# A change to a kernel

A Trainium2 kernel in raw Bass. Each change is traced through the code before it is run; then its result is given, and at the end why.

## The inputs

From the reference program:

~~~python
kernel_name = 'mk_early_fusion_embed_d1_tok_img512_r4_fb93b4'
~~~

The reference program's inputs, by name, type and shape:

~~~text
x: float32 [16, 1, 128, 128]
x_txt: int32 [16, 77]
mask_BS_f1_0: float32 [16, 77]
L0_tok_W1_w: float32 [128, 256]
L0_tok_W1_b: float32 [128]
L0_tok_W1_sw: float32 [128, 256]
L0_tok_W1_sb: float32 [128]
L0_tok_W2_w: float32 [128, 256]
L0_tok_W2_b: float32 [128]
L0_tok_W2_sw: float32 [128, 256]
L0_tok_W2_sb: float32 [128]
L0_tok_W3_w: float32 [128, 128]
L0_tok_W3_b: float32 [128]
L0_tok_eps_in1: float32 [256]
L0_tok_eps_out1: float32 [128]
L0_tok_eps_in2: float32 [256]
L0_tok_eps_out2: float32 [128]
L0_txt_item_emb: float32 [100001, 128]
L0_txt_pos_emb: float32 [200, 128]
L0_txt_Wq: float32 [4, 128, 128]
L0_txt_bq: float32 [4, 128]
L0_txt_Wk: float32 [4, 128, 128]
L0_txt_bk: float32 [4, 128]
L0_txt_Wv: float32 [4, 128, 128]
L0_txt_bv: float32 [4, 128]
L0_txt_Wo: float32 [4, 128, 128]
L0_txt_bo: float32 [4, 128]
L0_txt_ln1_g: float32 [4, 128]
L0_txt_ln1_b: float32 [4, 128]
L0_txt_ln2_g: float32 [4, 128]
L0_txt_ln2_b: float32 [4, 128]
L0_txt_W1: float32 [4, 128, 512]
L0_txt_b1: float32 [4, 512]
L0_txt_W2: float32 [4, 512, 128]
L0_txt_b2: float32 [4, 128]
L0_txt_lnf_g: float32 [128]
L0_txt_lnf_b: float32 [128]
L0_attn_w_qkv: float32 [384, 128]
L0_attn_b_qkv: float32 [384]
L0_attn_w_u: float32 [128, 128]
L0_attn_b_u: float32 [128]
L0_attn_w_out: float32 [128, 128]
L0_attn_b_out: float32 [128]
L0_ffn_gate_w: float32 [16, 128]
L0_ffn_expert_bias: float32 [16]
L0_ffn_shared_gate_up: float32 [256, 128]
L0_ffn_shared_down: float32 [128, 128]
L0_ffn_expert_gate_up: float32 [16, 256, 128]
L0_ffn_expert_down: float32 [16, 128, 128]
~~~

## The kernel

This version passes the check below. Parts that the changes do not touch are left out, as marked.

~~~python
from contextlib import ExitStack
import numpy as np
# ... lines 3 to 8 stand in the diff
ALU = mybir.AluOpType
ACT = mybir.ActivationFunctionType
AX = mybir.AxisListType
P = 128
D = 128
B = 16
NH, HD = 8, 16
VW = HD + 1
LAYERS = 4
S_IMG, S_TXT = 64, 77
S_ALL = S_IMG + S_TXT
K_JOINT = S_ALL // 2 + 1
IMG_TILES = B * S_IMG // P
TXT_TOKENS = B * S_TXT
TXT_TILES = -(-TXT_TOKENS // P)
TILES = IMG_TILES + TXT_TILES
LAST_ROWS = TXT_TOKENS - (TXT_TILES - 1) * P
COLS = TILES * P
T0 = IMG_TILES * P
FF = 4
E = 16
# ... lines 30 to 35 stand in the diff
EXP_CAP = 30.0
def groups_of(first, count):
    return [(t, min(4, first + count - t)) for t in range(first, first + count, 4)]
TXT_GROUPS = groups_of(IMG_TILES, TXT_TILES)
ALL_GROUPS = groups_of(0, TILES)
NG = len(TXT_GROUPS)
NA = len(ALL_GROUPS)
C_ID, C_CAUSAL, C_JOINT, C_MASKL, C_HEAD, C_POS = 0, 128, 205, 276, 353, 361
# ... lines 44 to 47 left out
V_ALL = 10
# ... lines 49 to 70 left out
def build(nc, a, out):
    ctx = ExitStack()
    with ctx:
        def sb(name, shape, dt=F32):
            return ctx.enter_context(nc.sbuf_tensor(name, shape, dt))
        def sem(name):
            return ctx.enter_context(nc.semaphore(name))
        const = sb("const", [P, C_ALL])
        ident = const[:, C_ID:C_ID + P]
# ... lines 80 to 86 left out
        eps_t = sb("eps_t", [P, TILES])
        half_t = sb("half_t", [P, TILES])
        x_tok = sb("x_tok", [P, TILES, D])
        x_norm = sb("x_norm", [P, TILES, D])
        hT = sb("hT", [P, COLS])
        qT = sb("qT", [P, COLS])
        kT = sb("kT", [P, COLS])
        uT = sb("uT", [P, COLS])
        ctxT = sb("ctxT", [P, COLS])
        stats = sb("stats", [P, TILES, 6])
        mv = sb("mv", [P, TILES, 2])
        wait_carrier = sb("wait_carrier", [1, 1])
# ... lines 99 to 105 stand in the diff
        pad_in = probsT[:].rearrange("p a b k -> p (a b k)")
# ... lines 107 to 149 stand in the diff
        s_txtin = sem("s_txtin")
# ... lines 151 to 157 stand in the diff
        s_masks = sem("s_masks")
        s_dve = sem("s_dve")
        s_act = sem("s_act")
        noise_ready = sem("noise_ready")
        tokw_ready = sem("tokw_ready")
        tok_psum = sem("tok_psum")
# ... lines 164 to 175 left out
        hT_sb = sem("hT_sb")
# ... lines 177 to 179 left out
        bias_added = sem("bias_added")
# ... lines 181 to 194 left out
        w2_psum = sem("w2_psum")
# ... lines 196 to 200 left out
        gates_sb = sem("gates_sb")
        gT_psum = sem("gT_psum")
        gT_sb = sem("gT_sb")
        g_psum, up_psum, gb_psum = sem("g_psum"), sem("up_psum"), sem("gb_psum")
        silu_sb = sem("silu_sb")
        su_sb = sem("su_sb")
        hg_sb = sem("hg_sb")
        d_psum = sem("d_psum")
        oT_sb = sem("oT_sb")
        oT_psum = sem("oT_psum")
        final_sb = sem("final_sb")
# ... lines 212 to 218 left out
        def joint_units():
            units = []
            for b in range(B):
                keys = kview(b % 2, K_JOINT)
                units.append(Unit(S_IMG, S_IMG, b * S_IMG, keys, v_joint[:, b], ident_bf[0:S_IMG, :],
                                  txt_mask[0:S_IMG, 0, 0:S_IMG], (b % 2) * S_IMG, b))
                units.append(Unit(S_TXT, K_JOINT, T0 + b * S_TXT, keys, v_joint[:, b], ident_bf[0:S_TXT, :],
                                  joint_mask[0:S_TXT, :], 2 * S_IMG + (b % 2) * S_TXT, b))
            return units
# ... lines 228 to 230 left out
        def attend_pe(pe, units, at, kexp_at):
            n = len(units)
            for i in range(n + 3):
                if i < n:
# ... lines 235 to 238 left out
                    for half in range(2):
                        s = 2 * (i % 2) + half
                        dst = ps[0:u.nq, s, 0:4 * u.nk]
# ... lines 242 to 248 left out
                if 0 <= i - 1 < n:
                    u, j = units[i - 1], i - 1
                    pe.wait_ge(probs_sb, at(j + 1))
                    if j >= 1:
                        pe.wait_ge(pTa_sb, at(j))
                    for h in range(NH):
                        if h == 4 and j >= 1:
                            pe.wait_ge(pTb_sb, at(j))
# ... lines 257 to 262 left out
                if 0 <= i - 2 < n:
                    u, j = units[i - 2], i - 2
                    pe.wait_ge(pTa_sb, at(j + 1))
                    if j >= 1:
                        pe.wait_ge(ctx_sb, at(j))
                    for h in range(NH):
                        if h == 4:
                            pe.wait_ge(pTb_sb, at(j + 1))
# ... lines 271 to 275 left out
                if i < n:
                    u = units[i]
                    pe.wait_ge(max_sb, at(i + 1))
# ... lines 279 to 284 left out
                            start=False, stop=True, skip_group_check=True)
                    last.then_inc(shifted_psum, 1)
                if 0 <= i - 3 < n:
                    u, j = units[i - 3], i - 3
                    pe.wait_ge(ctx_sb, at(j + 1))
                    if j % 4 == 0 and j >= 4:
# ... lines 291 to 297 stand in the diff
                    u, j = units[i - 1], i - 1
                    act.wait_ge(pTb_psum, at(j + 1))
                    if j >= 2:
                        act.wait_ge(o_psum, at(j - 1))
                    nc.scalar.activation(probsT[0:u.nk, j % 2, 1, 0:4 * u.nq], ps[0:u.nk, 5, 0:4 * u.nq],
                                         ACT.Copy).then_inc(pTb_sb, 1)
                if i < n:
                    u = units[i]
                    act.wait_ge(shifted_psum, at(i + 1))
                    if i >= 2:
                        act.wait_ge(pTb_psum, at(i - 1))
                    nc.scalar.activation(probs[0:u.nq, i % 2, :, 0:4 * u.nk], scores_at(i, u),
                                         ACT.Exp).then_inc(probs_sb, 1)
# ... lines 311 to 316 stand in the diff
                if i < n:
                    u = units[i]
                    dve.wait_ge(scores_psum, at(i + 1))
                    nc.vector.tensor_reduce(
                        neg_max[0:u.nq, i % 2, :].rearrange("p (a h) -> p a h", a=2),
                        scores_at(i, u).rearrange("p a (h k) -> p a h k", h=4),
                        AX.X, ALU.max, negate=True).then_inc(max_sb, 1)
                if 0 <= i - 1 < n:
                    u, j = units[i - 1], i - 1
                    dve.wait_ge(pTa_psum, at(j + 1))
                    if j >= 2:
                        dve.wait_ge(o_psum, at(j - 1))
                    nc.vector.tensor_copy(probsT[0:u.nk, j % 2, 0, 0:4 * u.nq],
                                          ps[0:u.nk, 4, 0:4 * u.nq]).then_inc(pTa_sb, 1)
                if 0 <= i - 2 < n:
                    u, j = units[i - 2], i - 2
                    dve.wait_ge(o_psum, at(j + 1))
                    o = ps[0:u.nq, 6, 0:NH * VW].rearrange("p (h w) -> p h w", h=NH)
                    nc.vector.reciprocal(r_den[0:u.nq, :], o[:, :, HD]).then_inc(rden_sb, 1)
                    dve.wait_ge(rden_sb, at(j + 1))
                    if j >= 2:
                        dve.wait_ge(c_psum, at(j - 1))
                    nc.vector.tensor_tensor(
                        ctx_sb_t[0:u.nq, j % 2, :].rearrange("p (h w) -> p h w", h=NH), o[:, :, 0:HD],
                        r_den[0:u.nq, :].unsqueeze(2).broadcast_to([u.nq, NH, HD]),
                        ALU.mult).then_inc(ctx_sb, 1)
        def spread_keys(slot, nk, parts):
            at, dst = 0, kview(slot, nk)
# ... lines 345 to 350 left out
        def norm_dve(dve, groups, at):
# ... lines 352 to 355 left out
            dve.wait_ge(ln_stats, at.norm())
# ... lines 357 to 361 left out
            for k, (t0, nt) in enumerate(groups):
                dve.wait_ge(ln_rstd, at(k + 1))
# ... lines 364 to 367 left out
        def norm_pool(pool, groups, at):
            for k, (t0, nt) in enumerate(groups):
                s = slice(t0, t0 + nt)
                pool.wait_ge(ln_mv, at(k + 1))
                nc.gpsimd.tensor_tensor(veps[:, s], mv[:, s, 1], eps_t[:, s], ALU.add).then_inc(ln_eps, 1)
                pool.wait_ge(ln_eps, at(k + 1))
                nc.gpsimd.tensor_tensor(rstd[:, s], veps[:, s], half_t[:, s], ALU.pow).then_inc(ln_rstd, 1)
# ... lines 375 to 385 left out
            return last
        def row_of(r, n, rows=P):
            return r[0:rows].unsqueeze(1).broadcast_to([rows, n, r.shape[1]])
        block = ctx.enter_context(nc.Block())
        @block.sync
        def _(sp):
            sp.dma_start(const[:], a["const"]).then_inc(s_const, 16)
            sp.dma_start(idx[:, 0:TXT_TILES - 1],
                         a["tokens"]).then_inc(s_txtin, 16)
            sp.dma_start(idx[0:LAST_ROWS, TXT_TILES - 1:TXT_TILES],
                         a["tokens_end"]).then_inc(s_txtin, 16)
            sp.dma_start(noise[:, 0:6], a["noise_cols"]).then_inc(s_tokin, 16)
            sp.dma_start(noise[:, 6:6 + 2 * D], a["noise_rows"].broadcast_to([P, 2 * D])).then_inc(s_tokin, 16)
            sp.dma_start(tok_w[:].rearrange("p m c o -> p (m c o)"), a["tok_w"]).then_inc(s_tokin, 16)
            sp.dma_start(tok_sw[:].rearrange("p m c o -> p (m c o)"), a["tok_sw"]).then_inc(s_tokin, 16)
            sp.dma_start(tok_w3[:], a["tok_w3"]).then_inc(s_tokin, 16)
            sp.dma_start(tok_b[:], a["tok_b"]).then_inc(s_tokin, 16)
            sp.dma_start(patches[:].rearrange("p c t -> p (c t)"), a["patches"]).then_inc(s_tokin, 16)
            sp.dma_start(jrow[:], a["jrow"].broadcast_to([P, JR_ALL])).then_inc(s_joint, 16)
            sp.dma_start(pad_in[PAD_ROW:PAD_ROW + 1, :], a["pad_row"]).then_inc(s_txtin, 16)
            sp.dma_start(pad_col[0:S_TXT, :], a["pad_col"]).then_inc(s_txtin, 16)
# ... lines 407 to 409 left out
            sp.dma_start(x_norm[0:LAST_ROWS, TILES - 1, :], a["pos"][n9:TXT_TOKENS, :]).then_inc(s_pos, 16)
            sp.dma_start(w_qkv_t[:], a["w_qkv"][0:P, :]).then_inc(s_wqkv, 16)
            sp.dma_start(vec[:], a["vec"][0:P, :]).then_inc(s_vec, 16)
            sp.dma_start(row[:], a["row"][0:1, :].broadcast_to([P, 3 * D])).then_inc(s_row, 16)
            sp.dma_start(w_o_t[:], a["w_o"][0:P, :]).then_inc(s_wo, 16)
            sp.dma_start(w_1_t[:], a["w_1"][0:P, :]).then_inc(s_w1, 16)
            sp.dma_start(w_2_t[:].rearrange("p f d -> p (f d)"), a["w_2"][0:P, :]).then_inc(s_w2, 16)
            with sp.Fori(1, LAYERS) as l:
                lo = l * P
                sp.wait_ge(v_psum, l * 4)
                sp.dma_start(w_qkv_t[:], a["w_qkv"][bass.ds(lo, P), :]).then_inc(s_wqkv, 16)
                sp.wait_ge(wo_psum, l * NG)
                sp.dma_start(w_o_t[:], a["w_o"][bass.ds(lo, P), :]).then_inc(s_wo, 16)
                sp.wait_ge(w1_psum, l * (NG * FF))
                sp.dma_start(w_1_t[:], a["w_1"][bass.ds(lo, P), :]).then_inc(s_w1, 16)
                sp.wait_ge(gelu_sb, l * (NG * FF))
                sp.dma_start(vec[:], a["vec"][bass.ds(lo, P), :]).then_inc(s_vec, 16)
                sp.wait_ge(bias_added, l * 2)
                sp.dma_start(row[:], a["row"][bass.ds(l, 1), :].broadcast_to([P, 3 * D])).then_inc(s_row, 16)
# ... lines 429 to 455 stand in the diff
                for b in range(B):
                    if b == 0:
                        pool.wait_ge(k_sb, l * NG + NG)
                    if b >= 2:
                        pool.wait_ge(scores_psum, l * B + (b - 1))
                    spread_keys(b % 2, S_TXT, [(T0 + b * S_TXT, S_TXT)])
                    if b == 3:
                        pool.wait_ge(xn_ready, l * (2 * NG) + NG)
                        pool.wait_ge(s_row, l * 16 + 16)
                        nc.gpsimd.tensor_tensor(x_tok[:, IMG_TILES:, :], x_tok[:, IMG_TILES:, :],
                                                row_of(row[:, R_BO:R_BO + D], TXT_TILES),
                                                ALU.add).then_inc(bias_added, 1)
                norm_pool(pool, TXT_GROUPS, lambda k: l * (2 * NG) + NG + k)
                pool.wait_ge(xn_ready, l * (2 * NG) + 2 * NG)
                nc.gpsimd.tensor_tensor(x_tok[:, IMG_TILES:, :], x_tok[:, IMG_TILES:, :],
                                        row_of(row[:, R_B2:R_B2 + D], TXT_TILES),
                                        ALU.add).then_inc(bias_added, 1)
            base = LAYERS * 2 * NG
            norm_pool(pool, TXT_GROUPS, lambda k: base + k)
            norm_pool(pool, ALL_GROUPS, lambda k: base + NG + k)
            for b in range(B):
                if b == 0:
                    pool.wait_ge(k_sb, LAYERS * NG + NA)
                if b >= 2:
                    pool.wait_ge(scores_psum, LAYERS * B + 2 * (b - 1))
                spread_keys(b % 2, K_JOINT, [(b * S_IMG, S_IMG), (T0 + b * S_TXT, K_JOINT - S_IMG)])
                if b == 3:
                    pool.wait_ge(xn_ready, base + NG + NA)
# ... lines 484 to 497 stand in the diff
            act.wait_ge(s_act, 2)
            nc.scalar.activation(noise_root[:], noise_abs[:], ACT.Sqrt).then_inc(noise_ready, 1)
            for c in range(2):
                act.wait_ge(tok_min, c + 1)
                nc.scalar.activation(gelu_t[:, 0, 2 * c, :], gelu_t[:, 0, 2 * c + 1, :],
                                     ACT.Exp).then_inc(tok_exp, 1)
            def text_ctx(g):
                w = 4 * S_TXT
                nc.scalar.activation(ctxT[:, T0 + g * w:T0 + (g + 1) * w], ps[:, 7, 0:w],
                                     ACT.Copy).then_inc(ctxT_sb, 1)
            def joint_ctx(g):
                wi, wt = 2 * S_IMG, 2 * S_TXT
                nc.scalar.activation(ctxT[:, g * wi:(g + 1) * wi], ps[:, 7, 0:wi], ACT.Copy)
                nc.scalar.activation(ctxT[:, T0 + g * wt:T0 + (g + 1) * wt], ps[:, 7, wi:wi + wt],
                                     ACT.Copy).then_inc(ctxT_sb, 1)
            def norm_out(groups, at, banks, gain, shift):
                for k, (t0, nt) in enumerate(groups):
                    act.wait_ge(xT_psum, at(k + 1))
                    dst, src = hT[:, t0 * P:(t0 + nt) * P], ps[:, banks[k], 0:nt * P]
                    if gain is None:
                        ins = nc.scalar.activation(dst, src, ACT.Copy)
                    else:
                        ins = nc.scalar.activation(dst, src, ACT.Identity, bias=shift, scale=gain)
                    ins.then_inc(hT_sb, 1)
            with act.Fori(0, LAYERS) as l:
# ... lines 523 to 525 left out
                for g, (t0, nt) in enumerate(TXT_GROUPS):
                    act.wait_ge(k_psum, l * NG + (g + 1))
                    nc.scalar.activation(kT[:, t0 * P:(t0 + nt) * P], ps[:, (6, 7, 0)[g], 0:nt * P],
                                         ACT.Identity, bias=vec[:, V_BK:V_BK + 1]).then_inc(k_sb, 1)
# ... lines 530 to 532 left out
                for g, (t0, nt) in enumerate(TXT_GROUPS):
                    if g == 2:
                        act.wait_ge(w2_psum, l * NG + 1)
                    for f in range(FF):
                        j = g * FF + f
                        act.wait_ge(w1_psum, l * (NG * FF) + (j + 1))
                        nc.scalar.activation(gelu_t[:, g % 2, f, 0:nt * P], ps[:, (6, 7, 0, 1, 2)[j % 5], 0:nt * P],
                                             ACT.Gelu, bias=vec[:, V_BF + f:V_BF + f + 1]).then_inc(gelu_sb, 1)
            base = LAYERS * 2 * NG
            act.wait_ge(s_joint, 48)
            norm_out(ALL_GROUPS, lambda k: base + k, (0, 1, 2, 3, 4), None, None)
            for g, (t0, nt) in enumerate(ALL_GROUPS):
                act.wait_ge(k_psum, LAYERS * NG + g + 1)
                nc.scalar.activation(kT[:, t0 * P:(t0 + nt) * P], ps[:, 6, 0:nt * P], ACT.Identity,
                                     bias=jvec[:, JV_BK:JV_BK + 1]).then_inc(k_sb, 1)
# ... lines 548 to 576 stand in the diff
            pe.wait_ge(s_const, 16)
            for c in range(2):
                for m in range(2):
                    for h in range(2):
                        last = nc.tensor.matmul(ps[:, 2 * m + c, :], tok_w[:, m, h, :],
# ... lines 582 to 590 left out
            with pe.Fori(0, LAYERS) as l:
                norm_pe(pe, TXT_GROUPS, lambda k: l * (2 * NG) + k, (0, 1, 2))
                pe.wait_ge(s_wqkv, l * 16 + 16)
                for g, (t0, nt) in enumerate(TXT_GROUPS):
                    pe.wait_ge(hT_sb, l * (2 * NG) + (g + 1))
# ... lines 596 to 632 left out
                def ffn_out(g):
# ... lines 634 to 640 left out
                    last.then_inc(w2_psum, 1)
# ... lines 642 to 649 left out
            base = LAYERS * 2 * NG
            norm_pe(pe, ALL_GROUPS, lambda k: base + NG + k, (0, 1, 2, 3, 4))
            pe.wait_ge(s_joint, 48)
            for g, (t0, nt) in enumerate(ALL_GROUPS):
                pe.wait_ge(hT_sb, base + g + 1)
# ... lines 655 to 670 left out
            pe.wait_ge(q_sb, LAYERS * NG + NA)
            pe.wait_ge(k_sb, LAYERS * NG + NA)
            pe.wait_ge(u_sb, NA)
            pe.wait_ge(v_sb, LAYERS * 4 + 4)
            attend_pe(pe, joint_units(), Passed(LAYERS), lambda k: LAYERS * B + k)
            for g, (t0, nt) in enumerate(ALL_GROUPS):
# ... lines 677 to 683 stand in the diff
                                        start=True, stop=True)
            last.then_inc(lg_psum, 1)
# ... lines 686 to 727 stand in the diff
            def link(ins):
                chain[0] += 1
                ins.then_inc(s_dve, 1)
                dve.wait_ge(s_dve, chain[0])
            dve.wait_ge(s_const, 16)
            dve.wait_ge(s_txtin, 64)
            nc.vector.tensor_copy(ident_bf[:], ident)
            nc.vector.tensor_copy(mask_l_bf[:], const[:, C_MASKL:C_MASKL + S_TXT])
            nc.vector.tensor_copy(joint_mask[:], const[:, C_JOINT:C_JOINT + K_JOINT])
            nc.vector.tensor_copy(txt_mask[0:PAD_ROW], row_of(const[:, C_CAUSAL:C_CAUSAL + S_TXT], B, PAD_ROW))
            r = slice(PAD_ROW, PAD_ROW + 1)
            nc.vector.tensor_scalar(txt_mask[r].rearrange("p b k -> p (b k)"), pad_in[r, :], 0.0, FAR,
                                    ALU.is_equal, ALU.mult)
            link(nc.vector.tensor_scalar(pad_col1[0:S_TXT, :], pad_col[0:S_TXT, :], 0.0, -1.0,
                                         ALU.is_equal, ALU.mult))
# ... lines 743 to 749 stand in the diff
            link(nc.vector.tensor_tensor(noise[:], noise_root[:], noise_sign[:], ALU.mult))
            for m in range(2):
                for h in range(2):
                    nc.vector.scalar_tensor_tensor(
                        tok_sw[:, m, h, :], tok_sw[:, m, h, :], noise[:, 2 * m + h:2 * m + h + 1],
# ... lines 755 to 760 left out
            nc.vector.tensor_tensor(tok_w[:], tok_w[:], tok_sw[:], ALU.add).then_inc(tokw_ready, 1)
# ... lines 762 to 766 left out
            nc.vector.tensor_tensor(x_tok[0:LAST_ROWS, TILES - 1, :], x_tok[0:LAST_ROWS, TILES - 1, :],
                                    x_norm[0:LAST_ROWS, TILES - 1, :], ALU.add).then_inc(x_upd, 1)
            for c in range(2):
                dve.wait_ge(tok_psum, c + 1)
                nc.vector.tensor_scalar(gelu_t[:, 0, 2 * c + 1, :], ps[:, c, :], tok_bn[:, 0:1], EXP_CAP,
                                        ALU.add, ALU.min).then_inc(tok_min, 1)
            for c in range(2):
# ... lines 774 to 782 left out
                nc.vector.scalar_tensor_tensor(gelu_t[:, 1, c, :], ps[:, 2 + c, :], tok_bn[:, 1:2], t,
                                               ALU.add, ALU.mult).then_inc(tok_mid, 1)
# ... lines 785 to 819 left out
            base = LAYERS * 2 * NG
# ... lines 821 to 830 left out
            for g, (t0, nt) in enumerate(ALL_GROUPS):
                dve.wait_ge(q_psum, LAYERS * NG + g + 1)
# ... lines 833 to 835 left out
            for j in range(4):
                dve.wait_ge(v_psum, LAYERS * 4 + j + 1)
                nc.vector.tensor_tensor(
# ... lines 839 to 841 left out
                    .broadcast_to([K_JOINT, 4, NH, HD]), ALU.add).then_inc(v_sb, 1)
            attend_dve(dve, joint_units(), lambda k: LAYERS * B + k)
            for g, (t0, nt) in enumerate(ALL_GROUPS):
                s = slice(t0 * P, (t0 + nt) * P)
                dve.wait_ge(silu_ctx, g + 1)
                dve.wait_ge(u_sb, NA)
                nc.vector.tensor_tensor(uT[:, s], uT[:, s], hT[:, s], ALU.mult).then_inc(gated_sb, 1)
            dve.wait_ge(bias_added, 2 * LAYERS + 1)
            add_back(ALL_GROUPS, x_joint, lambda k: LAYERS * NG + k, wo_psum)
            dve.wait_ge(x_joint, NA)
# ... lines 852 to 860 left out
            for k in range(3):
                last = nc.vector.tensor_tensor(
                    (route, route2, route3)[k][:], row_of(const[:, C_IOTA:C_IOTA + E], TILES),
                    place[:, :, k:k + 1].broadcast_to([P, TILES, E]), ALU.is_equal)
            link(last)
            link(nc.vector.tensor_tensor(route[:], route[:], route2[:], ALU.add))
            link(nc.vector.tensor_tensor(route[:], route[:], route3[:], ALU.add))
            link(nc.vector.tensor_tensor(aff[:], aff[:], route[:], ALU.mult))
# ... lines 869 to 905 stand in the diff
    i, j = np.arange(S_TXT)[:, None], np.arange(S_TXT)[None, :]
    c[:S_TXT, C_CAUSAL:C_CAUSAL + S_TXT] = np.where(j > i, FAR, 0.0)
    i, j = S_IMG + np.arange(S_TXT)[:, None], np.arange(K_JOINT)[None, :]
    c[:S_TXT, C_JOINT:C_JOINT + K_JOINT] = np.where((j <= i) & (i + j <= S_ALL), 0.0, FAR)
    c[:S_TXT, C_MASKL:C_MASKL + S_TXT] = np.eye(S_TXT)
# ... lines 911 to 919 left out
def kernel(**inputs):
# ... lines 921 to 923 left out
    def t(name):
        return f[name]
# ... lines 926 to 930 left out
    tokens = t("x_txt").reshape(TXT_TOKENS)
    layers = range(LAYERS)
    arrays = {
# ... lines 934 to 952 left out
        "vec": np.concatenate([
            np.concatenate([np.stack([t("L0_txt_" + n)[l] for n in ("ln1_g", "ln1_b", "bq", "bk", "ln2_g", "ln2_b")],
                                     axis=1), t("L0_txt_b1")[l].reshape(FF, P).T], axis=1) for l in layers], axis=0),
        "row": np.concatenate([t("L0_txt_bv"), t("L0_txt_bo"), t("L0_txt_b2")], axis=1),
        "jw": np.concatenate([t("L0_attn_w_qkv").T, t("L0_attn_w_u").T, t("L0_attn_w_out").T], axis=1),
# ... lines 958 to 967 stand in the diff
    given, aps = {}, {}
    for name in _NAMES:
        v = np.ascontiguousarray(arrays[name])
        given["in_" + name] = v
        aps[name] = nc.dram_tensor("in_" + name, v.shape, mybir.dt.from_np(v.dtype), kind="ExternalInput").ap()
# ... lines 973 to 976 left out
~~~

## The check

Each version is built for the chip and then run in the instruction-level simulator with its race detector on. The run must end, and the outputs must be finite and agree with the reference within bounds. A version can fail by a data race, a semaphore race, a deadlock, NaN or inf, wrong values, a read of memory that it has not written, or a refusal by the build. The simulator fills memory that was never written with NaN and refuses most reads of bytes that still belong to an earlier tile.

## Change 1, to the kernel above

~~~diff
--- before.py
+++ after.py
@@ -3,6 +3,7 @@
 import concourse.bass as bass
 from concourse import mybir
 F32 = mybir.dt.float32
+F32R = mybir.dt.float32r
 BF16 = mybir.dt.bfloat16
 I32 = mybir.dt.int32
 U32 = mybir.dt.uint32
@@ -30,6 +31,8 @@
 CHUNK_TILES = 3
 CHUNK = CHUNK_TILES * P
 CHUNKS = TILES // CHUNK_TILES
+EW = 3 * D
+STAGE = 4
 EPS = 1e-5
 FAR = -1e30
 Q_SCALE = 1.0 / np.sqrt(HD)
@@ -99,7 +102,6 @@
         veps = sb("veps", [P, TILES])
         rstd = sb("rstd", [P, TILES])
         k_exp = sb("k_exp", [P, 2, NH * S_TXT])
-        v_txt = sb("v_txt", [P, B, NH, VW])
         v_joint = sb("v_joint", [P, B, NH, VW])
         probs = sb("probs", [P, 2, 2, 4 * S_TXT])
         probsT = sb("probsT", [P, 2, 2, 4 * S_TXT])
@@ -107,43 +109,53 @@
         neg_max = sb("neg_max", [P, 2, NH], BF16)
         r_den = sb("r_den", [P, NH])
         ctx_sb_t = sb("ctx_sb_t", [P, 2, D])
-        gelu_t = sb("gelu_t", [P, 2, FF, 512])
-        w_qkv_t = sb("w_qkv_t", [P, 3 * D])
-        w_o_t = sb("w_o_t", [P, D])
-        w_1_t = sb("w_1_t", [P, FF * D])
-        w_2_t = sb("w_2_t", [P, FF, D])
-        vec = sb("vec", [P, V_ALL])
-        row = sb("row", [P, 3 * D])
         jw = sb("jw", [P, 5 * D])
         jvec = sb("jvec", [P, 3])
         jrow = sb("jrow", [P, JR_ALL])
         idx = sb("idx", [P, TXT_TILES], I32)
-        patches = sb("patches", [P, 2, T0])
-        tok_w = sb("tok_w", [P, 2, 2, D])
-        tok_sw = sb("tok_sw", [P, 2, 2, D])
-        tok_w3 = sb("tok_w3", [P, D])
-        tok_b = sb("tok_b", [P, 4])
-        noise = sb("noise", [P, 6 + 2 * D])
-        noise_abs = sb("noise_abs", [P, 6 + 2 * D])
-        noise_root = sb("noise_root", [P, 6 + 2 * D])
-        noise_sign = sb("noise_sign", [P, 6 + 2 * D])
-        tok_bn = sb("tok_bn", [P, 2])
-        pos_b = sb("pos_b", [P, D])
-        w_gu = sb("w_gu", [P, E + 1, 2 * D])
-        w_dn = sb("w_dn", [P, E + 1, D])
         w_gate = sb("w_gate", [P, E])
-        select = sb("select", [P, E, P])
-        aff = sb("aff", [P, TILES, E])
-        route = sb("route", [P, TILES, E])
-        route2 = sb("route2", [P, TILES, E])
-        route3 = sb("route3", [P, TILES, E])
+        select = sb("select", [P, E, P], F32R)
+        gateT = sb("gateT", [P, COLS], F32R)
         top8 = sb("top8", [P, TILES, 8])
         place = sb("place", [P, TILES, 8], U32)
         gsum = sb("gsum", [P, TILES])
-        gateT = sb("gateT", [P, COLS])
+        oT_t = sb("oT_t", [P, CHUNK])
         slots = qT[:].rearrange("p (k s t) -> p k s t", k=3, s=2)
         silu_t, su_t, hg_t = slots[:, 0], slots[:, 1], slots[:, 2]
-        oT_t = sb("oT_t", [P, CHUNK])
+        def after_keys(k):
+            n = TILES * E
+            return kT[:, k * n:(k + 1) * n].rearrange("p (t e) -> p t e", t=TILES)
+        aff, route, route2, route3 = (after_keys(k) for k in range(4))
+        with ExitStack() as early:
+            def sbe(name, shape, dt=F32):
+                return early.enter_context(nc.sbuf_tensor(name, shape, dt))
+            v_txt = sbe("v_txt", [P, B, NH, VW])
+            gelu_t = sbe("gelu_t", [P, 2, FF, 512])
+            w_qkv_t = sbe("w_qkv_t", [P, 3 * D])
+            w_o_t = sbe("w_o_t", [P, D])
+            w_1_t = sbe("w_1_t", [P, FF * D])
+            w_2_t = sbe("w_2_t", [P, FF, D])
+            vec = sbe("vec", [P, V_ALL])
+            row = sbe("row", [P, 3 * D])
+            patches = sbe("patches", [P, 2, T0])
+            tok_w = sbe("tok_w", [P, 2, 2, D])
+            tok_sw = sbe("tok_sw", [P, 2, 2, D])
+            tok_w3 = sbe("tok_w3", [P, D])
+            tok_b = sbe("tok_b", [P, 4])
+            noise = sbe("noise", [P, 6 + 2 * D])
+            noise_abs = sbe("noise_abs", [P, 6 + 2 * D])
+            noise_root = sbe("noise_root", [P, 6 + 2 * D])
+            noise_sign = sbe("noise_sign", [P, 6 + 2 * D])
+            tok_bn = sbe("tok_bn", [P, 2])
+            pos_b = sbe("pos_b", [P, D])
+        w_stage = sb("w_stage", [P, STAGE, EW])
+        w_hi = sb("w_hi", [P, E + 1, EW], F32R)
+        w_lo = sb("w_lo", [P, E + 1, EW], F32R)
+        h_hi = sb("h_hi", [P, COLS], F32R)
+        h_lo = sb("h_lo", [P, COLS], F32R)
+        hg_hi = sb("hg_hi", [P, 2, CHUNK], F32R)
+        hg_lo = sb("hg_lo", [P, 2, CHUNK], F32R)
+        gates = sb("gates", [P, TILES, 2 * E], F32R)
         ps = ctx.enter_context(nc.psum_tensor("ps", [P, 8, 512], F32))
         s_const = sem("s_const")
         s_tokin = sem("s_tokin")
@@ -151,7 +163,14 @@
         s_pos = sem("s_pos")
         s_gather = sem("s_gather")
         s_joint = sem("s_joint")
-        s_moe = sem("s_moe")
+        s_gate = sem("s_gate")
+        s_expert = [sem(f"s_expert{k}") for k in range(STAGE)]
+        whi_sb = sem("whi_sb")
+        wlo_sb = sem("wlo_sb")
+        hhi_sb = sem("hhi_sb")
+        hlo_sb = sem("hlo_sb")
+        hghi_sb = sem("hghi_sb")
+        hglo_sb = sem("hglo_sb")
         s_wqkv, s_wo, s_w1, s_w2 = sem("s_wqkv"), sem("s_wo"), sem("s_w1"), sem("s_w2")
         s_vec, s_row = sem("s_vec"), sem("s_row")
         s_zero = sem("s_zero")
@@ -291,7 +310,7 @@
                         pe.wait_ge(ctxT_sb, at.group(j // 4))
                     nc.tensor.transpose(ps[:, 7, u.c_off:u.c_off + u.nq], ctx_sb_t[0:u.nq, j % 2, :],
                                         ident[0:u.nq, 0:u.nq]).then_inc(c_psum, 1)
-        def attend_act(act, units, at, evict_ctx):
+        def attend_act(act, units, at, evict_ctx, beside=lambda i: None):
             n = len(units)
             for i in range(n + 3):
                 if 0 <= i - 1 < n:
@@ -311,6 +330,7 @@
                 if 0 <= i - 3 < n and (i - 3) % 4 == 3:
                     act.wait_ge(c_psum, at(i - 2))
                     evict_ctx((i - 3) // 4)
+                beside(i)
         def attend_dve(dve, units, at):
             n = len(units)
             for i in range(n + 2):
@@ -429,27 +449,36 @@
                 sp.wait_ge(w2_psum, l * NG)
                 sp.dma_start(w_2_t[:].rearrange("p f d -> p (f d)"), a["w_2"][bass.ds(lo, P), :]
                              ).then_inc(s_w2, 16)
+            sp.wait_ge(w2_psum, LAYERS * NG)
+            sp.wait_ge(bias_added, LAYERS * 2)
+            for e in range(E + 1):
+                if e >= STAGE:
+                    sp.wait_ge(wlo_sb, e - STAGE + 1)
+                    sp.wait_ge(whi_sb, e - STAGE + 1)
+                sp.dma_start(w_stage[:, e % STAGE, :], a["w_exp"][e * P:(e + 1) * P, :]
+                             ).then_inc(s_expert[e % STAGE], 16)
             with sp.Fori(0, CHUNKS) as c:
-                sp.wait_ge(final_sb, c + 2)
+                sp.wait_ge(final_sb, c + 1)
                 sp.dma_start(out[bass.ds(c * CHUNK, CHUNK), :].rearrange("(t p) d -> p t d", p=P),
                              x_tok[:, bass.ds(c * CHUNK_TILES, CHUNK_TILES), :]).then_inc(s_out, 16)
             sp.wait_ge(s_out, 16 * CHUNKS)
         @block.gpsimd
         def _(pool):
             nc.gpsimd.memset(x_tok[:, TILES - 1, :], 0.0).then_inc(s_zero, 1)
-            nc.gpsimd.memset(ctxT[:, T0 + TXT_TOKENS:COLS], 0.0).then_inc(s_zero, 1)
-            nc.gpsimd.memset(eps_t[:], EPS).then_inc(s_zero, 1)
-            nc.gpsimd.memset(half_t[:], -0.5).then_inc(s_zero, 1)
-            nc.gpsimd.memset(v_joint[:], 1.0).then_inc(s_zero, 1)
-            nc.gpsimd.memset(gateT[:], 0.0).then_inc(s_zero, 1)
-            pool.wait_ge(s_txtin, 64)
-            pool.wait_ge(s_zero, 6)
+            pool.wait_ge(s_txtin, 32)
+            pool.wait_ge(s_zero, 1)
             for t in range(TXT_TILES):
                 rows = P if t < TXT_TILES - 1 else LAST_ROWS
                 pool.indirect_dma_start(
                     out=x_tok[0:rows, IMG_TILES + t, :], out_offset=None, in_=a["item_emb"],
                     in_offset=bass.IndirectOffsetOnAxis(ap=idx[0:rows, t:t + 1], axis=0)
                 ).then_inc(s_gather, 16)
+            nc.gpsimd.memset(ctxT[:, T0 + TXT_TOKENS:COLS], 0.0).then_inc(s_zero, 1)
+            nc.gpsimd.memset(eps_t[:], EPS).then_inc(s_zero, 1)
+            nc.gpsimd.memset(half_t[:], -0.5).then_inc(s_zero, 1)
+            nc.gpsimd.memset(v_joint[:], 1.0).then_inc(s_zero, 1)
+            nc.gpsimd.memset(gateT[:].bitcast(F32), 0.0).then_inc(s_zero, 1)
+            pool.wait_ge(s_zero, 6)
             pool.wait_ge(s_const, 16)
             with pool.Fori(0, LAYERS) as l:
                 norm_pool(pool, TXT_GROUPS, lambda k: l * (2 * NG) + k)
@@ -484,14 +513,29 @@
                     pool.wait_ge(s_joint, 48)
                     nc.gpsimd.tensor_tensor(x_tok[:], x_tok[:], row_of(jrow[:, JR_BO:JR_BO + D], TILES),
                                             ALU.add).then_inc(bias_added, 1)
+                for e in (b, b + 1) if b == B - 1 else (b,):
+                    pool.wait_ge(whi_sb, e + 1)
+                    nc.gpsimd.tensor_tensor(w_lo[:, e, :], w_stage[:, e % STAGE, :], w_hi[:, e, :].bitcast(F32),
+                                            ALU.subtract).then_inc(wlo_sb, 1)
             norm_pool(pool, ALL_GROUPS, lambda k: base + NG + NA + k)
+            for g, (t0, nt) in enumerate(ALL_GROUPS):
+                s = slice(t0 * P, (t0 + nt) * P)
+                pool.wait_ge(hhi_sb, g + 1)
+                nc.gpsimd.tensor_tensor(h_lo[:, s], hT[:, s], h_hi[:, s].bitcast(F32),
+                                        ALU.subtract).then_inc(hlo_sb, 1)
+            n = 2 * (E + 1)
+            with pool.Fori(0, CHUNKS // 2) as c:
+                for p in range(n):
+                    pool.wait_ge(hghi_sb, c * n + (p + 1))
+                    if p >= 2:
+                        pool.wait_ge(d_psum, c * n + (p - 1))
+                    nc.gpsimd.tensor_tensor(hg_lo[:, p % 2, :], hg_t[:, p % 2, :], hg_hi[:, p % 2, :].bitcast(F32),
+                                            ALU.subtract).then_inc(hglo_sb, 1)
         @block.scalar
         def _(act):
             act.dma_start(jw[:], a["jw"]).then_inc(s_joint, 16)
             act.dma_start(jvec[:], a["jvec"]).then_inc(s_joint, 16)
-            act.dma_start(w_gu[:].rearrange("p e f -> p (e f)"), a["w_gu"]).then_inc(s_moe, 16)
-            act.dma_start(w_dn[:].rearrange("p e f -> p (e f)"), a["w_dn"]).then_inc(s_moe, 16)
-            act.dma_start(w_gate[:], a["w_gate"]).then_inc(s_moe, 16)
+            act.dma_start(w_gate[:], a["w_gate"]).then_inc(s_gate, 16)
             act.wait_ge(s_tokin, 16 * 7)
             nc.scalar.activation(noise_abs[:], noise[:], ACT.Abs).then_inc(s_act, 1)
             nc.scalar.activation(noise_sign[:], noise[:], ACT.Sign).then_inc(s_act, 1)
@@ -548,29 +592,49 @@
                 act.wait_ge(u_psum, g + 1)
                 nc.scalar.activation(uT[:, t0 * P:(t0 + nt) * P], ps[:, 7, 0:nt * P], ACT.Identity,
                                      bias=jvec[:, JV_BU:JV_BU + 1]).then_inc(u_sb, 1)
-            attend_act(act, joint_units(), lambda k: LAYERS * B + k, joint_ctx)
+            def split_weights(i):
+                if i >= 2 and i % 2 == 0:
+                    for e in range(i // 2 - 1, i // 2 + (i == 2 * B)):
+                        act.wait_ge(s_expert[e % STAGE], 16 * (e // STAGE + 1))
+                        nc.scalar.activation(w_hi[:, e, :], w_stage[:, e % STAGE, :], ACT.Copy).then_inc(whi_sb, 1)
+            attend_act(act, joint_units(), lambda k: LAYERS * B + k, joint_ctx, split_weights)
             act.wait_ge(ctxT_sb, LAYERS * 4 + 8)
             for g, (t0, nt) in enumerate(ALL_GROUPS):
                 nc.scalar.activation(hT[:, t0 * P:(t0 + nt) * P], ctxT[:, t0 * P:(t0 + nt) * P],
                                      ACT.Silu).then_inc(silu_ctx, 1)
             norm_out(ALL_GROUPS, lambda k: base + NA + k, (0, 1, 2, 3, 4), None, None)
+            for g, (t0, nt) in enumerate(ALL_GROUPS):
+                s = slice(t0 * P, (t0 + nt) * P)
+                act.wait_ge(hT_sb, base + NA + g + 1)
+                nc.scalar.activation(h_hi[:, s], hT[:, s], ACT.Copy).then_inc(hhi_sb, 1)
             act.wait_ge(lg_psum, 1)
-            nc.scalar.activation(aff[:].rearrange("p t e -> p (t e)"), ps[:, 5, 0:TILES * E],
+            nc.scalar.activation(kT[:, 0:TILES * E], ps[:, 5, 0:TILES * E],
                                  ACT.Sigmoid).then_inc(aff_sb, 1)
             for g, (t0, nt) in enumerate(ALL_GROUPS):
                 act.wait_ge(gT_psum, g + 1)
-                nc.scalar.activation(gateT[0:E, t0 * P:(t0 + nt) * P], ps[0:E, (6, 7, 0, 1, 2)[g], 0:nt * P],
+                nc.scalar.activation(gateT[0:2 * E, t0 * P:(t0 + nt) * P], ps[0:2 * E, (6, 7, 0, 1, 2)[g], 0:nt * P],
                                      ACT.Copy).then_inc(gT_sb, 1)
-            n = E + 1
-            with act.Fori(0, CHUNKS) as c:
-                for e in range(n):
-                    act.wait_ge(g_psum, c * n + (e + 1))
-                    if e >= 2:
-                        act.wait_ge(su_sb, c * n + (e - 1))
-                    nc.scalar.activation(silu_t[:, e % 2, :], ps[:, e % 2, 0:CHUNK],
-                                         ACT.Silu).then_inc(silu_sb, 1)
-                act.wait_ge(d_psum, c * n + n)
-                nc.scalar.activation(oT_t[:], ps[:, 6, 0:CHUNK], ACT.Copy).then_inc(oT_sb, 1)
+            n = 2 * (E + 1)
+            with act.Fori(0, CHUNKS // 2) as c:
+                for p in range(n + 5):
+                    if p < n:
+                        act.wait_ge(g_psum, c * n + (p + 1))
+                        if p >= 2:
+                            act.wait_ge(su_sb, c * n + (p - 1))
+                        nc.scalar.activation(silu_t[:, p % 2, :], ps[:, p % 2, 0:CHUNK],
+                                             ACT.Silu).then_inc(silu_sb, 1)
+                    if 0 <= p - 1 < n:
+                        j = p - 1
+                        act.wait_ge(hg_sb, c * n + (j + 1))
+                        if j >= 2:
+                            act.wait_ge(d_psum, c * n + (j - 1))
+                        nc.scalar.activation(hg_hi[:, j % 2, :], hg_t[:, j % 2, :], ACT.Copy).then_inc(hghi_sb, 1)
+                    if p >= 4 and (p - 4) % (E + 1) == E:
+                        k = (p - 4) // (E + 1)
+                        act.wait_ge(d_psum, c * n + (k + 1) * (E + 1))
+                        if k == 1:
+                            act.wait_ge(oT_psum, c * 2 + 1)
+                        nc.scalar.activation(oT_t[:], ps[:, 6 + k, 0:CHUNK], ACT.Copy).then_inc(oT_sb, 1)
         @block.tensor
         def _(pe):
             pe.wait_ge(tokw_ready, 1)
@@ -677,7 +741,7 @@
                 pe.wait_ge(gated_sb, g + 1)
                 project_tokens(jw[:, 4 * D:5 * D], uT, t0, nt, 3 + g).then_inc(wo_psum, 1)
             norm_pe(pe, ALL_GROUPS, lambda k: base + NG + NA + k, (0, 1, 2, 3, 4))
-            pe.wait_ge(s_moe, 48)
+            pe.wait_ge(s_gate, 16)
             pe.wait_ge(hT_sb, base + 2 * NA)
             for t in range(TILES):
                 last = nc.tensor.matmul(ps[:, 5, t * E:(t + 1) * E], hT[:, t * P:(t + 1) * P], w_gate[:],
@@ -686,42 +750,48 @@
             pe.wait_ge(gates_sb, 1)
             for g, (t0, nt) in enumerate(ALL_GROUPS):
                 for t in range(t0, t0 + nt):
-                    last = nc.tensor.transpose(ps[0:E, (6, 7, 0, 1, 2)[g], (t - t0) * P:(t - t0 + 1) * P],
-                                               aff[:, t, :], ident)
+                    last = nc.tensor.transpose(ps[0:2 * E, (6, 7, 0, 1, 2)[g], (t - t0) * P:(t - t0 + 1) * P],
+                                               gates[:, t, :].bitcast(F32), ident)
                 last.then_inc(gT_psum, 1)
             pe.wait_ge(gT_sb, NA)
-            n = E + 1
-            with pe.Fori(0, CHUNKS) as c:
-                tok = bass.ds(c * CHUNK, CHUNK)
-                def down(e):
-                    if e < E:
-                        pe.wait_ge(hg_sb, c * E + (e + 1))
-                    else:
-                        pe.wait_ge(su_sb, c * n + n)
-                    nc.tensor.matmul(ps[:, 6, 0:CHUNK], w_dn[:, e, :], hg_t[:, e % 2, :],
-                                     start=(e == 0), stop=(e == E)).then_inc(d_psum, 1)
-                for e in range(n):
-                    if e >= 2:
-                        pe.wait_ge(silu_sb, c * n + (e - 1))
-                    nc.tensor.matmul(ps[:, e % 2, 0:CHUNK], w_gu[:, e, 0:D], hT[:, tok],
-                                     start=True, stop=True).then_inc(g_psum, 1)
-                    if e >= 2:
-                        pe.wait_ge(su_sb, c * n + (e - 1))
-                    nc.tensor.matmul(ps[:, 2 + e % 2, 0:CHUNK], w_gu[:, e, D:2 * D], hT[:, tok],
-                                     start=True, stop=True).then_inc(up_psum, 1)
-                    if e < E:
-                        if e >= 2:
-                            pe.wait_ge(hg_sb, c * E + (e - 1))
-                        nc.tensor.matmul(ps[:, 4 + e % 2, 0:CHUNK], select[:, e, :], gateT[:, tok],
-                                         start=True, stop=True).then_inc(gb_psum, 1)
-                    if e >= 1:
-                        down(e - 1)
-                down(E)
-                pe.wait_ge(final_sb, c + 1)
-                pe.wait_ge(oT_sb, c + 1)
-                for t in range(CHUNK_TILES):
-                    last = nc.tensor.transpose(ps[:, 7, t * P:(t + 1) * P], oT_t[:, t * P:(t + 1) * P], ident)
-                last.then_inc(oT_psum, 1)
+            pe.wait_ge(hlo_sb, NA)
+            pe.wait_ge(wlo_sb, E + 1)
+            n = 2 * (E + 1)
+            def split_product(dst, w, e, x_hi, x_lo, start=True, stop=True):
+                nc.tensor.matmul(dst, w_lo[:, e, w * D:(w + 1) * D], x_hi, start=start, stop=False)
+                nc.tensor.matmul(dst, w_hi[:, e, w * D:(w + 1) * D], x_hi, start=False, stop=False)
+                return nc.tensor.matmul(dst, w_hi[:, e, w * D:(w + 1) * D], x_lo, start=False, stop=stop)
+            with pe.Fori(0, CHUNKS // 2) as c:
+                for p in range(n + 4):
+                    k, e = divmod(p, E + 1)
+                    if p < n:
+                        tok = bass.ds(c * (2 * CHUNK) + k * CHUNK, CHUNK)
+                        if p >= 2:
+                            pe.wait_ge(silu_sb, c * n + (p - 1))
+                        split_product(ps[:, p % 2, 0:CHUNK], 0, e, h_hi[:, tok], h_lo[:, tok]
+                                      ).then_inc(g_psum, 1)
+                        if p >= 2:
+                            pe.wait_ge(su_sb, c * n + (p - 1))
+                        split_product(ps[:, 2 + p % 2, 0:CHUNK], 1, e, h_hi[:, tok], h_lo[:, tok]
+                                      ).then_inc(up_psum, 1)
+                        if e < E:
+                            nc.tensor.matmul(ps[:, 4 + p % 2, 0:CHUNK], select[:, e, :], gateT[:, tok],
+                                             start=True, stop=True).then_inc(gb_psum, 1)
+                    if 0 <= p - 2 < n:
+                        j = p - 2
+                        kj, ej = divmod(j, E + 1)
+                        pe.wait_ge(hglo_sb, c * n + (j + 1))
+                        if ej == 0 and kj == 0:
+                            pe.wait_ge(final_sb, c * 2)
+                        split_product(ps[:, 6 + kj, 0:CHUNK], 2, ej, hg_hi[:, j % 2, :], hg_lo[:, j % 2, :],
+                                      start=(ej == 0), stop=(ej == E)).then_inc(d_psum, 1)
+                    if p >= 3 and (p - 3) % (E + 1) == E:
+                        kj = (p - 3) // (E + 1)
+                        pe.wait_ge(oT_sb, c * 2 + (kj + 1))
+                        for t in range(CHUNK_TILES):
+                            last = nc.tensor.transpose(ps[:, 6 + kj, t * P:(t + 1) * P],
+                                                       oT_t[:, t * P:(t + 1) * P], ident)
+                        last.then_inc(oT_psum, 1)
         @block.vector
         def _(dve):
             chain = [0]
@@ -743,7 +813,8 @@
             nc.vector.tensor_scalar(
                 v_txt[0:S_TXT, :, :, HD], pad_col1[0:S_TXT, :].unsqueeze(2).broadcast_to([S_TXT, B, NH]),
                 1.0, None, ALU.add)
-            nc.vector.tensor_copy(select[:], ident[:, 0:E].unsqueeze(2).broadcast_to([P, E, P])
+            link(nc.vector.tensor_tensor(gsum[:, 0:E], ident[:, 0:E], ident[:, E:2 * E], ALU.add))
+            nc.vector.tensor_copy(select[:], gsum[:, 0:E].unsqueeze(2).broadcast_to([P, E, P])
                                   ).then_inc(s_masks, 1)
             dve.wait_ge(noise_ready, 1)
             dve.wait_ge(s_tokin, 16 * 7)
@@ -869,37 +940,42 @@
             link(nc.vector.tensor_reduce(gsum[:], aff[:], AX.X, ALU.add))
             link(nc.vector.tensor_scalar(gsum[:], gsum[:], 1e-9, None, ALU.add))
             link(nc.vector.reciprocal(veps[:], gsum[:]))
-            nc.vector.tensor_tensor(aff[:], aff[:], veps[:].unsqueeze(2).broadcast_to([P, TILES, E]),
-                                    ALU.mult).then_inc(gates_sb, 1)
-            nc.vector.memset(wait_carrier[:], 0.0).then_inc(final_sb, 1)
-            n = E + 1
-            with dve.Fori(0, CHUNKS) as c:
-                def silu_up(e):
-                    if e == E:
-                        dve.wait_ge(d_psum, c * n + (e - 1))
-                    dve.wait_ge(up_psum, c * n + (e + 1))
-                    dve.wait_ge(silu_sb, c * n + (e + 1))
-                    dst = hg_t if e == E else su_t
-                    return nc.vector.tensor_tensor(dst[:, e % 2, :], silu_t[:, e % 2, :],
-                                                   ps[:, 2 + e % 2, 0:CHUNK], ALU.mult)
-                silu_up(0).then_inc(su_sb, 1)
-                for e in range(E):
-                    if e + 1 < E:
-                        silu_up(e + 1).then_inc(su_sb, 1)
-                    if e >= 2:
-                        dve.wait_ge(d_psum, c * n + (e - 1))
-                    dve.wait_ge(gb_psum, c * E + (e + 1))
-                    dve.wait_ge(su_sb, c * n + (e + 1))
-                    nc.vector.tensor_tensor(hg_t[:, e % 2, :], su_t[:, e % 2, :], ps[:, 4 + e % 2, 0:CHUNK],
-                                            ALU.mult).then_inc(hg_sb, 1)
-                silu_up(E).then_inc(su_sb, 1)
-                dve.wait_ge(oT_psum, c + 1)
-                xs = x_tok[:, bass.ds(c * CHUNK_TILES, CHUNK_TILES), :]
-                nc.vector.tensor_tensor(xs, xs, ps[:, 7, 0:CHUNK].rearrange("p (t d) -> p t d", t=CHUNK_TILES),
-                                        ALU.add).then_inc(final_sb, 1)
+            link(nc.vector.tensor_tensor(aff[:], aff[:], veps[:].unsqueeze(2).broadcast_to([P, TILES, E]), ALU.mult))
+            link(nc.vector.tensor_copy(gates[:, :, 0:E], aff[:]))
+            nc.vector.tensor_tensor(gates[:, :, E:2 * E], aff[:], gates[:, :, 0:E].bitcast(F32),
+                                    ALU.subtract).then_inc(gates_sb, 1)
+            n = 2 * (E + 1)
+            with dve.Fori(0, CHUNKS // 2) as c:
+                for p in range(n + 4):
+                    if p < n:
+                        dve.wait_ge(up_psum, c * n + (p + 1))
+                        dve.wait_ge(silu_sb, c * n + (p + 1))
+                        shared = p % (E + 1) == E
+                        if shared:
+                            dve.wait_ge(hglo_sb, c * n + (p - 1))
+                        ins = nc.vector.tensor_tensor((hg_t if shared else su_t)[:, p % 2, :], silu_t[:, p % 2, :],
+                                                      ps[:, 2 + p % 2, 0:CHUNK], ALU.mult)
+                        ins.then_inc(su_sb, 1)
+                        if shared:
+                            dve.wait_ge(su_sb, c * n + (p + 1))
+                            nc.vector.memset(wait_carrier[:], 0.0).then_inc(hg_sb, 1)
+                        else:
+                            dve.wait_ge(gb_psum, c * (2 * E) + (p - p // (E + 1) + 1))
+                            dve.wait_ge(su_sb, c * n + (p + 1))
+                            if p >= 2:
+                                dve.wait_ge(hglo_sb, c * n + (p - 1))
+                            nc.vector.tensor_tensor(hg_t[:, p % 2, :], su_t[:, p % 2, :],
+                                                    ps[:, 4 + p % 2, 0:CHUNK], ALU.mult).then_inc(hg_sb, 1)
+                    if p >= 3 and (p - 3) % (E + 1) == E:
+                        k = (p - 3) // (E + 1)
+                        dve.wait_ge(oT_psum, c * 2 + (k + 1))
+                        xs = x_tok[:, bass.ds(c * (2 * CHUNK_TILES) + k * CHUNK_TILES, CHUNK_TILES), :]
+                        nc.vector.tensor_tensor(
+                            xs, xs, ps[:, 6 + k, 0:CHUNK].rearrange("p (t d) -> p t d", t=CHUNK_TILES),
+                            ALU.add).then_inc(final_sb, 1)
 _NAMES = ["const", "tokens", "tokens_end", "noise_cols", "noise_rows", "tok_w", "tok_sw", "tok_w3", "tok_b", "patches",
           "pad_row", "pad_col", "pos", "item_emb", "w_qkv", "w_o", "w_1", "w_2", "vec", "row", "jw", "jvec",
-          "jrow", "w_gu", "w_dn", "w_gate"]
+          "jrow", "w_exp", "w_gate"]
 def constants():
     c = np.zeros((P, C_ALL), np.float32)
     c[:, C_ID:C_ID + P] = np.eye(P)
@@ -958,10 +1034,11 @@
         "jvec": np.stack([t("L0_attn_b_qkv")[0:D], t("L0_attn_b_qkv")[D:2 * D], t("L0_attn_b_u")], axis=1),
         "jrow": np.concatenate([t("L0_attn_b_qkv")[2 * D:], t("L0_attn_b_out"), t("L0_tok_W3_b"), t("L0_txt_lnf_g"),
                                 t("L0_txt_lnf_b"), t("L0_ffn_expert_bias")])[None, :],
-        "w_gu": np.concatenate([t("L0_ffn_expert_gate_up").transpose(2, 0, 1),
-                                t("L0_ffn_shared_gate_up").T[:, None, :]], axis=1).reshape(P, (E + 1) * 2 * D),
-        "w_dn": np.concatenate([t("L0_ffn_expert_down").transpose(2, 0, 1),
-                                t("L0_ffn_shared_down").T[:, None, :]], axis=1).reshape(P, (E + 1) * D),
+        "w_exp": np.concatenate([
+            np.concatenate([t("L0_ffn_expert_gate_up").transpose(0, 2, 1), t("L0_ffn_expert_down").transpose(0, 2, 1)],
+                           axis=2),
+            np.concatenate([t("L0_ffn_shared_gate_up").T, t("L0_ffn_shared_down").T], axis=1)[None]],
+            axis=0).reshape((E + 1) * P, EW),
         "w_gate": t("L0_ffn_gate_w").T,
     }
     nc = _bacc.Bacc("TRN2", target_bir_lowering=False, num_devices=1)
~~~

### Trace

1. Hunks in order.
 - Constants and SBUF: adds F32R, `EW`=384, `STAGE`=4. `select` and `gateT` become F32R, `aff`/`route*` become views of `kT`, and the text and token tensors move into an `early` scope. `w_stage`, `w_hi`, `w_lo`, `h_*`, `hg_*` and `gates` are allocated after that scope closes.
 - Semaphores: `s_moe` becomes `s_gate`, four `s_expert`, and the hi/lo counters.
 - `attend_act` gains `beside`.
 - Sync: expert DMAs; output waits `final_sb` at c+1.
 - Pool: gathers move ahead of five memsets and wait `s_txtin` 32 instead of 64; lo parts are added.
 - ACT: weight, h and hg splits; expert loop over 34 phases.
 - PE: three-term products, banks 0 to 7, 34 phases plus a tail.
 - DVE: summed select, split gates, new expert loop.
 - Host: `w_exp` replaces `w_gu`/`w_dn`.

2. Space. Removed: the early tensors (v_txt 8704, gelu_t 16384, w_qkv_t 1536, w_o_t 512, w_1_t 2048, w_2_t 2048, vec 40, row 1536, patches 8192, tok_w and tok_sw 4096, tok_w3 512, tok_b 16, four noise tensors 4192, tok_bn 8, pos_b 512) = 50336 bytes; w_gu and w_dn 26112; four route tensors 4608. That is 81056. Added: w_stage 6144, w_hi and w_lo 52224, h_hi and h_lo 18432, hg_hi and hg_lo 6144, gates 2304 = 85248. Growth is 4192 bytes. Unprinted tensors prevent a full total, so nothing is refused on the printed lines.

3. Does `w_stage` overwrite live text data? It covers the first 6144 bytes of the old v_txt. Sync waits `w2_psum` at LAYERS*NG and `bias_added` at LAYERS*2 before the first expert DMA. The last text feed-forward follows text attention, so v_txt and gelu_t have been read. `row`'s last printed reader, the second Pool add of layer 3, raises `bias_added` to 8. ACT and Pool reach w_hi and w_lo through `s_expert` and `whi_sb`. The last uses of pos_b are left out. Closed for the printed uses.

4. Staging slots. For e=4, Sync waits `wlo_sb` 1 and `whi_sb` 1, so both readers of slot 0 are done. ACT waits `s_expert[0]` at 32. Only one DMA per semaphore is in flight, which avoids mixed increments. ACT splits e=0 at i=2, e=15 and e=16 at i=32, and e=16 again at i=34; Pool takes 15 and 16 at b=15. `units` has 32 entries and the loop reaches i=34. PE later waits `wlo_sb` 17. Closed for the reuse of the `w_stage` slots.

5. Gathers. `pool.wait_ge(s_txtin, 32)` stands for the two idx DMAs, but pad_row and pad_col also add 16 each to `s_txtin` from Sync with no wait between. The Trainium skill, on why a DMA increments by 16, says that when transfers in flight share a semaphore, a later one's early engine increments can fill the count before an earlier one has landed. Seven token loads stand between, and they order nothing. So value 32 can in principle be reached with idx incomplete. This is a possible semaphore race; whether it is reported depends on whether DMAs of one queue count as ordered. The old wait at 64 was the total and had no such ambiguity.

6. Moved memsets. The last tile of x_tok is cleared first, and `s_zero` 1 is waited before the gathers, so that gather lands on cleared memory. The other five precede `s_zero` 6. The F32 bitcast on `gateT` writes zeros to rows that `select` multiplies by zero. Closed.

7. New views. ACT writes `kT[:, 0:288]` after `lg_psum`; attention, which read kT through Pool's `spread_keys`, has ended by then. The summed select puts ones on rows e and 16+e; gates hold hi in 0 to 15 and lo in 16 to 31, and 32 rows are transposed. Values add up. Closed.

8. Expert loop, hg slots. DVE phase 2 waits `hglo_sb` 1 before rewriting hg_t slot 0. Pool's phase 0 followed `hghi_sb` 1, so both readers are done. hg_hi phase 2 waits `d_psum` 1, the matmul that read slot 0. For p=16, DVE waits `hglo_sb` 15, which covers phase 14. Closed.

9. Expert loop, output banks. At p=19, k=0: ACT waits `d_psum` 17 and copies bank 6, PE waits `oT_sb` 1 and transposes into bank 6, and DVE waits `oT_psum` 1. PE starts bank 7 at its own j=17. At the next c, `final_sb` c*2 protects bank 6. Closed.

10. Gate and up banks. At p=2, PE waits `silu_sb` 1 before bank 0, since ACT's silu of phase 0 read it. It waits `su_sb` 1 before bank 2, since DVE's su of phase 0 read that. Both closed.

11. Gate-broadcast banks 4 and 5. The removed loop had `pe.wait_ge(hg_sb, c * E + (e - 1))` before this matmul. The new loop has only `if e < E:` and then `nc.tensor.matmul(ps[:, 4 + p % 2, 0:CHUNK], select[:, e, :], gateT[:, tok]`. Does another wait cover it? Take p=2, bank 4. The earlier reader is DVE's hg of phase 0, `su_t[:, p % 2, :], ps[:, 4 + p % 2, 0:CHUNK]`. DVE's order is su(0), which raises `su_sb` to 1, then waits, then hg(0), which raises `hg_sb`. PE has passed `silu_sb` 1 and `su_sb` 1. Both can hold before hg(0) has started.

12. Could the down product give the order? In trip p=2 the wait `hglo_sb` 1 (j=0), which implies hg(0), comes after the bank 4 matmul in PE's program. In trip 1 the test `0 <= p - 2` fails. In a middle trip, p=10, the last down wait was j=7, `hglo_sb` 8, covering hg(7); bank 4 was read by hg(8). One phase short. At p=33, e=16, so no broadcast is made; the last, p=32, has the same gap with hg(30).

13. Consequence: after su(0), PE runs three up matmuls and then writes bank 4, while DVE reads it for hg(0) with nothing ordering the two. The Trainium skill's PSUM page says a TensorE write and a VectorE access to one bank and quadrant at once raise a collision, and that the hardware does not arbitrate. The three matmuls delay the write but are no order.

14. Remaining: `gb_psum` counts 2E per c. DVE's p - p//17 + 1 gives 16 at p=15 and 17 at p=17, matching. The shared phase's memset raises `hg_sb` after waiting su. No deadlock appears: every wait's producer stands earlier in the pipeline.

15. Weighing: the missing `hg_sb` wait leaves an unordered write and read of banks 4 and 5 in nearly every phase, on every schedule by the semaphores alone. The `s_txtin` 32 wait stands earlier in time but depends on DMA completion order. The forecast is a data race on the gate-broadcast banks, with the semaphore race as the main alternative.

Verdict before the run: it fails with a data race (chance of passing: 8 in 100).

### Result

The version failed with a semaphore race.

~~~text
SemaphoreRace: SP (I-63) increments semaphore 102:s_txtin from 32 to 48 and is not ordered after Pool (I-197)'s wait for it >= 32, which can be met by SP (I-53) (incremented it to 16), SP (I-54) (incremented it to 32) and also by SP (I-54) (incremented it to 32) and this update: on hardware the wait may pass after either.
~~~

## Trying a fix

Step 5 found it: I-197 is Pool's `s_txtin` wait for 32, I-53 and I-54 raise it to 32, and I-63, a pad load, can help fill it. Pads need their own semaphore. The patch also closes step 11's separate gap on banks 4 and 5.

~~~diff
--- before.py
+++ after.py
@@ -161,4 +161,5 @@
         s_tokin = sem("s_tokin")
         s_txtin = sem("s_txtin")
+        s_pad = sem("s_pad")
         s_pos = sem("s_pos")
         s_gather = sem("s_gather")
@@ -423,6 +424,6 @@
             sp.dma_start(patches[:].rearrange("p c t -> p (c t)"), a["patches"]).then_inc(s_tokin, 16)
             sp.dma_start(jrow[:], a["jrow"].broadcast_to([P, JR_ALL])).then_inc(s_joint, 16)
-            sp.dma_start(pad_in[PAD_ROW:PAD_ROW + 1, :], a["pad_row"]).then_inc(s_txtin, 16)
-            sp.dma_start(pad_col[0:S_TXT, :], a["pad_col"]).then_inc(s_txtin, 16)
+            sp.dma_start(pad_in[PAD_ROW:PAD_ROW + 1, :], a["pad_row"]).then_inc(s_pad, 16)
+            sp.dma_start(pad_col[0:S_TXT, :], a["pad_col"]).then_inc(s_pad, 16)
             n9 = (TXT_TILES - 1) * P
             sp.dma_start(x_norm[:, IMG_TILES:TILES - 1, :],
@@ -776,4 +777,6 @@
                                       ).then_inc(up_psum, 1)
                         if e < E:
+                            if p >= 2:
+                                pe.wait_ge(hg_sb, c * n + (p - 1))
                             nc.tensor.matmul(ps[:, 4 + p % 2, 0:CHUNK], select[:, e, :], gateT[:, tok],
                                              start=True, stop=True).then_inc(gb_psum, 1)
@@ -801,5 +804,5 @@
                 dve.wait_ge(s_dve, chain[0])
             dve.wait_ge(s_const, 16)
-            dve.wait_ge(s_txtin, 64)
+            dve.wait_ge(s_pad, 32)
             nc.vector.tensor_copy(ident_bf[:], ident)
             nc.vector.tensor_copy(mask_l_bf[:], const[:, C_MASKL:C_MASKL + S_TXT])
~~~

Pool's 32 becomes the total of `s_txtin`, and DVE's 32 the total of `s_pad`, so no uncounted increment remains. For banks 4 and 5, `hg_sb` counts every phase, shared ones included, so p - 1 covers the read in phase p - 2 without a cycle. The risks are one more semaphore, a left-out wait on `s_txtin` at 64, and faults the first message hid, in the float32r products or reused SBUF. Passing is likelier than not. Chance of passing: 77 in 100.

The patched version deadlocked.

~~~text
DeadlockException: Deadlock detected!
simulate(): machine quiescent with 20 timeline(s) still parked — deadlock:
  core 0 I-129: parked on SemWait { wait: SyncWait { sync_type: semaphore, id: 113, ant_name: Some("wlo_sb"), wait_mode: sem_ge_imm, wait_value: Some(1), wait_reg: None }, receive_overhead_ns: 0 }
  core 0 I-2424: parked on SemWait { wait: SyncWait { sync_type: semaphore, id: 152, ant_name: Some("kexp_sb"), wait_mode: sem_ge_imm, wait_value: Some(66), wait_reg: None }, receive_overhead_ns: 12 }
  core 0 I-388: parked on SemWait { wait: SyncWait { sync_type: semaphore, id: 112, ant_name: Some("whi_sb"), wait_mode: sem_ge_imm, wait_value: Some(1), wait_reg: None }, receive_overhead_ns: 35 }
  core 0 I-389: parked on DeviceAcquire { device: Engine { engine: Pool, component: WAIT_STAGE }, role: OTHER, parts: DeviceParts { mask: 65535, mode: 0 } }
[cut]
~~~

### A second try, on top of the first

The semaphore race is gone, and a deadlock that it hid shows. Pool's I-388 waits `whi_sb` 1 in joint b=0, after spreading only batch 0's keys. ACT makes that first split after trip 2, whose exp needs unit 2 of batch 1. I-2424, likely PE, waits `kexp_sb` 66, which is LAYERS * B + 2, so likely that second spread; Sync's I-129 waits `wlo_sb` 1. The list is cut. `split_weights` must split e in trip 2e, which needs only batch e. The expert loop has the same slip, contrary to steps 9 and 14: PE's trip 19 ends waiting `oT_sb` 1, but ACT copies in trip 20, after `g_psum` 21 from PE's trip 20. Copying at p - 3 breaks that cycle.

~~~diff
--- before.py
+++ after.py
@@ -595,6 +595,6 @@
                                      bias=jvec[:, JV_BU:JV_BU + 1]).then_inc(u_sb, 1)
             def split_weights(i):
-                if i >= 2 and i % 2 == 0:
-                    for e in range(i // 2 - 1, i // 2 + (i == 2 * B)):
+                if i <= 2 * B and i % 2 == 0:
+                    for e in (i // 2,):
                         act.wait_ge(s_expert[e % STAGE], 16 * (e // STAGE + 1))
                         nc.scalar.activation(w_hi[:, e, :], w_stage[:, e % STAGE, :], ACT.Copy).then_inc(whi_sb, 1)
@@ -631,6 +631,6 @@
                             act.wait_ge(d_psum, c * n + (j - 1))
                         nc.scalar.activation(hg_hi[:, j % 2, :], hg_t[:, j % 2, :], ACT.Copy).then_inc(hghi_sb, 1)
-                    if p >= 4 and (p - 4) % (E + 1) == E:
-                        k = (p - 4) // (E + 1)
+                    if p >= 3 and (p - 3) % (E + 1) == E:
+                        k = (p - 3) // (E + 1)
                         act.wait_ge(d_psum, c * n + (k + 1) * (E + 1))
                         if k == 1:
~~~

Trips 0, 2 to 32 now split experts 0 to 16, so Pool's wait at b needs only batch b, and trip 32 needs no further keys. Slot reuse at e waits for Pool's part e - 4, already done. In trip 19 ACT needs `g_psum` 20 and `d_psum` 17, both raised before PE's wait; trip 36 is alike. Left-out lines, the float32r products and reused SBUF remain untested beyond this point. Chance of passing: 75 in 100.

The patched version passed the check.

The simulator reported no race and no deadlock in this run; the patched version was not run on a chip. The two patches cure the race and the deadlock in the joint attention, and keep the early gathers. Trip 2e was not the only place for the split: by the printed lines trip 2e + 1 also needs only batch e. The `hg_sb` wait, which orders PE behind DVE again, and the p - 3 copy had no run of their own. That PE waits `kexp_sb` for the second spread was a marked guess at left-out lines.

## Why change 1 failed

Where a wait for at least a count counts DMA increments, as here, an increment that it did not count is safe only when ordered after the wait or after the increments counted. Before the change, `pool.wait_ge(s_txtin, 64)` needed the whole total, so order did not matter.

A chip can be harmed (not run). The Trainium skill's DMA page says completion is not FIFO per issuing engine, and that an HWDGE load on k engines posts 16 − k at once. The gathers could then read an unfinished `idx`.

The deadlock has its own rule: an engine runs its program in order, so a wait must not depend on anything that the same engine does later.

The trace in hindsight. Step 5 held the cause but left open whether one queue orders DMAs; their completions are not ordered across engines. Step 15 then ranked it below the bank race as dependent on completion order.

Steps 11 to 13 look sound: the patched version adds the wait, though no run reported that race.

Step 4 closed the staging without asking which batch's keys ACT's trip 2 needs, and the second run deadlocked there. Step 9 put ACT's first output copy at p=19, but `(p - 4) % (E + 1) == E` put it at p=20. Step 14 was then wrong that every wait's producer stands earlier.

To carry over. When a wait counts fewer than all the increments of its semaphore, check that each increment left out is ordered after the wait or after the increments counted; for DMAs, issue order on one queue does not by itself settle this. When work is interleaved into a pipeline, check for each wait that its producer needs nothing from later in the waiting engine's own program.
